# First full version of the fused GCN2 and LSTM kernel: adjacency counts by one-hot matmuls, a ring of eight PSUM banks shared by all dense stages, and a looped recurrence over 1250 steps

A Trainium2 kernel in raw Bass, reviewed for correctness before it was run.

## The reference

~~~python
import numpy as np
import jax
import jax.numpy as jnp
def _softmax(x, axis=-1):
    return jax.nn.softmax(x, axis=axis)
def _gelu(x):
    return jax.nn.gelu(x, approximate=True)
def _silu(x):
    return jax.nn.silu(x)
def _sigmoid(x):
    return jax.nn.sigmoid(x)
def _layernorm(x, axis=-1, eps=1e-05):
    m = jnp.mean(x, axis=axis, keepdims=True)
    v = jnp.var(x, axis=axis, keepdims=True)
    return (x - m) / jnp.sqrt(v + eps)
def _scatter_add(tgt, idx, src, axis=0):
    return tgt.at[idx].add(src)
def _segment_sum(src, seg, n):
    return jax.ops.segment_sum(src, seg, n)
kernel_name = 'mk_gnn_ffn_d1_gnn_r8_aaa181'
def setup_inputs(seed: int=0):
    np.random.seed(seed)
    _w = jnp.asarray
    def _rec_inputs():
        import jax
        import jax.numpy as jnp
        _gk = jax.random.key(seed)
        x = -6.415e-05 + 1 * jax.random.normal(jax.random.fold_in(_gk, 1), (1250, 512), jnp.float32)
        src = jax.random.randint(jax.random.fold_in(_gk, 2), (20000,), 0, 1250, jnp.int32)
        dst = jnp.minimum((1250 * jax.random.uniform(jax.random.fold_in(_gk, 3), (20000,)) ** 2.0).astype(jnp.int32), 9999)
        _o = jnp.argsort(dst, stable=True)
        src = src[_o]
        dst = dst[_o]
        return (x, src, dst)
    x, src, dst = _rec_inputs()
    def _L0_gnn_setup():
        import jax, jax.numpy as jnp
        import numpy as np
        N, E, D_IN, D_H = (2500, 40000, 512, 512)
        ALPHA = 0.1
        LAMBDA = 1.0
        def _gcn2_layer(h, h0, src, dst, norm, w1, w2, b, layer):
            beta = float(np.log(LAMBDA / layer + 1.0))
            x = h * norm
            agg = jax.ops.segment_sum(x[src], dst, num_segments=h.shape[0])
            agg = agg * norm
            f = agg * (1.0 - ALPHA)
            f0 = h0 * ALPHA
            rst = (1.0 - beta) * f + beta * (f @ w1) + (1.0 - beta) * f0 + beta * (f0 @ w2) + b
            return jax.nn.relu(rst)
        key = jax.random.key(seed)
        ks = jax.random.split(key, 12)
        feat = jax.random.normal(ks[0], (N, D_IN), dtype=jnp.float32)
        src = jax.random.randint(ks[1], (E,), 0, N, dtype=jnp.int32)
        dst = jax.random.randint(ks[2], (E,), 0, N, dtype=jnp.int32)
        s = 0.05
        fc_w = jax.random.normal(ks[3], (D_H, D_IN), dtype=jnp.float32) * s
        fc_b = jax.random.normal(ks[4], (D_H,), dtype=jnp.float32) * s
        w1_1 = jax.random.normal(ks[5], (D_H, D_H), dtype=jnp.float32) * s
        w2_1 = jax.random.normal(ks[6], (D_H, D_H), dtype=jnp.float32) * s
        b_1 = jax.random.normal(ks[7], (D_H,), dtype=jnp.float32) * s
        w1_2 = jax.random.normal(ks[8], (D_H, D_H), dtype=jnp.float32) * s
        w2_2 = jax.random.normal(ks[9], (D_H, D_H), dtype=jnp.float32) * s
        b_2 = jax.random.normal(ks[10], (D_H,), dtype=jnp.float32) * s
        return {'feat': feat, 'src': src, 'dst': dst, 'fc_w': fc_w, 'fc_b': fc_b, 'w1_1': w1_1, 'w2_1': w2_1, 'b_1': b_1, 'w1_2': w1_2, 'w2_2': w2_2, 'b_2': b_2}
    _L0_gnn_all = _L0_gnn_setup()
    _L0_gnn_in = {k: v for k, v in _L0_gnn_all.items() if k in ('fc_w', 'fc_b', 'w1_1', 'w2_1', 'b_1', 'w1_2', 'w2_2', 'b_2')}
    del _L0_gnn_all
    def _L0_ffn_setup():
        import jax, jax.numpy as jnp
        import numpy as np
        INPUT_SIZE = 512
        HIDDEN_SIZE = 512
        key = jax.random.key(seed)
        ks = jax.random.split(key, 9)
        B, T, I, H = (64, 512, INPUT_SIZE, HIDDEN_SIZE)
        scale = 1.0 / np.sqrt(I + H)
        x = jax.random.normal(ks[0], (B, T, I), dtype=jnp.float32)
        def lin(kw, kb):
            W = jax.random.uniform(kw, (I + H, H), minval=-scale, maxval=scale, dtype=jnp.float32)
            b = jax.random.uniform(kb, (H,), minval=-scale, maxval=scale, dtype=jnp.float32)
            return (W, b)
        W_f, b_f = lin(ks[1], ks[2])
        W_i, b_i = lin(ks[3], ks[4])
        W_c, b_c = lin(ks[5], ks[6])
        W_o, b_o = lin(ks[7], ks[8])
        return {'x': x, 'W_f': W_f, 'b_f': b_f, 'W_i': W_i, 'b_i': b_i, 'W_c': W_c, 'b_c': b_c, 'W_o': W_o, 'b_o': b_o}
    _L0_ffn_all = _L0_ffn_setup()
    _L0_ffn_in = {k: v for k, v in _L0_ffn_all.items() if k in ('W_f', 'b_f', 'W_i', 'b_i', 'W_c', 'b_c', 'W_o', 'b_o')}
    del _L0_ffn_all
    return {'x': x, 'src': src, 'dst': dst, 'L0_gnn_fc_w': _L0_gnn_in['fc_w'], 'L0_gnn_fc_b': _L0_gnn_in['fc_b'], 'L0_gnn_w1_1': _L0_gnn_in['w1_1'], 'L0_gnn_w2_1': _L0_gnn_in['w2_1'], 'L0_gnn_b_1': _L0_gnn_in['b_1'], 'L0_gnn_w1_2': _L0_gnn_in['w1_2'], 'L0_gnn_w2_2': _L0_gnn_in['w2_2'], 'L0_gnn_b_2': _L0_gnn_in['b_2'], 'L0_ffn_W_f': _L0_ffn_in['W_f'], 'L0_ffn_b_f': _L0_ffn_in['b_f'], 'L0_ffn_W_i': _L0_ffn_in['W_i'], 'L0_ffn_b_i': _L0_ffn_in['b_i'], 'L0_ffn_W_c': _L0_ffn_in['W_c'], 'L0_ffn_b_c': _L0_ffn_in['b_c'], 'L0_ffn_W_o': _L0_ffn_in['W_o'], 'L0_ffn_b_o': _L0_ffn_in['b_o']}
def reference(x, src, dst, L0_gnn_fc_w, L0_gnn_fc_b, L0_gnn_w1_1, L0_gnn_w2_1, L0_gnn_b_1, L0_gnn_w1_2, L0_gnn_w2_2, L0_gnn_b_2, L0_ffn_W_f, L0_ffn_b_f, L0_ffn_W_i, L0_ffn_b_i, L0_ffn_W_c, L0_ffn_b_c, L0_ffn_W_o, L0_ffn_b_o):
    import jax
    import jax.numpy as jnp
    def _L0_gnn_ref(feat, src, dst, fc_w, fc_b, w1_1, w2_1, b_1, w1_2, w2_2, b_2):
        import jax, jax.numpy as jnp
        import numpy as np
        N, E, D_IN, D_H = (2500, 40000, 512, 512)
        ALPHA = 0.1
        LAMBDA = 1.0
        def _gcn2_layer(h, h0, src, dst, norm, w1, w2, b, layer):
            beta = float(np.log(LAMBDA / layer + 1.0))
            x = h * norm
            agg = jax.ops.segment_sum(x[src], dst, num_segments=h.shape[0])
            agg = agg * norm
            f = agg * (1.0 - ALPHA)
            f0 = h0 * ALPHA
            rst = (1.0 - beta) * f + beta * (f @ w1) + (1.0 - beta) * f0 + beta * (f0 @ w2) + b
            return jax.nn.relu(rst)
        n = feat.shape[0]
        h = feat @ fc_w.T + fc_b
        deg = jax.ops.segment_sum(jnp.ones_like(dst, dtype=h.dtype), dst, num_segments=n)
        norm = jnp.clip(deg, 1.0, None) ** (-0.5)
        norm = norm[:, None]
        res = _gcn2_layer(h, h, src, dst, norm, w1_1, w2_1, b_1, layer=1)
        out = _gcn2_layer(res, h, src, dst, norm, w1_2, w2_2, b_2, layer=2)
        return out
    def _L0_ffn_ref(x, W_f, b_f, W_i, b_i, W_c, b_c, W_o, b_o):
        import jax, jax.numpy as jnp
        import numpy as np
        INPUT_SIZE = 512
        HIDDEN_SIZE = 512
        B, T, I = x.shape
        H = W_f.shape[1]
        h0 = jnp.zeros((B, H), dtype=x.dtype)
        c0 = jnp.zeros((B, H), dtype=x.dtype)
        def step(carry, x_t):
            h_prev, c_prev = carry
            combined = jnp.concatenate((x_t, h_prev), axis=1)
            f_t = jax.nn.sigmoid(combined @ W_f + b_f)
            i_t = jax.nn.sigmoid(combined @ W_i + b_i)
            c_tilde = jnp.tanh(combined @ W_c + b_c)
            c_t = f_t * c_prev + i_t * c_tilde
            o_t = jax.nn.sigmoid(combined @ W_o + b_o)
            h_t = o_t * jnp.tanh(c_t)
            return ((h_t, c_t), h_t)
        _, hs = jax.lax.scan(step, (h0, c0), jnp.swapaxes(x, 0, 1))
        return jnp.swapaxes(hs, 0, 1)
    x = x + _L0_gnn_ref(_layernorm(x, axis=-1), src, dst, L0_gnn_fc_w, L0_gnn_fc_b, L0_gnn_w1_1, L0_gnn_w2_1, L0_gnn_b_1, L0_gnn_w1_2, L0_gnn_w2_2, L0_gnn_b_2)
    x = x + _L0_ffn_ref(_layernorm(x, axis=-1)[None], L0_ffn_W_f, L0_ffn_b_f, L0_ffn_W_i, L0_ffn_b_i, L0_ffn_W_c, L0_ffn_b_c, L0_ffn_W_o, L0_ffn_b_o)[0]
    return x
_drawn_inputs = setup_inputs
def setup_inputs(seed=0):
    import zlib
    import numpy as np
    out = dict(_drawn_inputs(seed))
    spreads = {}
    factors = {'L0_gnn_fc_b': 3.595,
     'L0_gnn_w2_1': 5.481,
     'L0_gnn_b_1': 3.331,
     'L0_ffn_W_f': 4.816,
     'L0_ffn_b_f': 64.0,
     'L0_ffn_W_i': 2.897,
     'L0_ffn_b_i': 64.0,
     'L0_ffn_b_c': 7.274,
     'L0_ffn_W_o': 2.81,
     'L0_ffn_b_o': 61.563}
    for name, (base, spread) in spreads.items():
        noise = np.random.default_rng([zlib.crc32(name.encode()), seed]).standard_normal(out[name].shape)
        drawn = base * np.exp(spread * noise) if base else spread * noise
        out[name] = jnp.asarray(drawn.astype(out[name].dtype))
    for name, factor in factors.items():
        out[name] = (out[name] * factor).astype(out[name].dtype)
    return out
~~~

## The kernel

A first version; none has passed the check yet.

The kernel turns the edge list into a dense count matrix by multiplying bf16 one-hot rows on the TensorEngine, so that both message-passing sums become plain matmuls against `adj`. Every later PSUM use outside the recurrence takes a number from the table `counts`, and the number gives its bank and the values to wait for on `filled` and `emptied`. After the two GCN2 layers the residual is normalized again, the input half of all four LSTM gates is computed in one pass, and the recurrence runs as a hardware loop. One SBUF arena is reused across phases to hold everything on chip.

~~~python
from contextlib import ExitStack
import math
import concourse.bass as bass
from concourse import mybir
F32 = mybir.dt.float32
BF16 = mybir.dt.bfloat16
I32 = mybir.dt.int32
I16 = mybir.dt.int16
ALU = mybir.AluOpType
ACT = mybir.ActivationFunctionType
P = 128
BANKS = 8
BANK = 512
ALPHA = 0.1
LAMBDA = 1.0
EPS = 1e-5
def gnn_lstm_kernel(nc, x, src, dst, fc_w, fc_b, w1_1, w2_1, b_1, w1_2, w2_2, b_2,
                    W_f, b_f, W_i, b_i, W_c, b_c, W_o, b_o, out):
    N, D = x.shape
    E = src.shape[0]
    K = D // P
    R = 125
    T = N // R
    ET = E // R
    CT = 5
    CHUNKS = ET // CT
    G = 4 * K
    NBLK = [(a, min(BANK, N - a)) for a in range(0, N, BANK)]
    B = len(NBLK)
    assert T * R == N and ET * R == E and CHUNKS * CT == ET and CHUNKS % 2 == 0 and T % 2 == 0
    with ExitStack() as ctx:
        def sb(name, shape, dt=F32):
            return ctx.enter_context(nc.sbuf_tensor(name, shape, dt))
        def sem(name):
            return ctx.enter_context(nc.semaphore(name))
        X_AT = 0
        ROWS_AT = X_AT + T * D
        GW_AT = ROWS_AT + T * D
        A_AT = GW_AT + 6 * K * D
        COL_AT = A_AT + T * N
        END = COL_AT + 3 * K * N
        arena = sb("arena", [P, END])
        def region(at, n, parts=P):
            return arena[0:parts, at:at + n]
        xr = region(X_AT, T * D, R).rearrange("p (t d) -> p t d", t=T)
        rows = region(ROWS_AT, T * D, R).rearrange("p (t d) -> p t d", t=T)
        gw = [region(GW_AT + n * K * D, K * D).rearrange("p (k d) -> p k d", k=K) for n in range(6)]
        fcw, fct, w11, w21, w12, w22 = gw
        adj = region(A_AT, T * N, R).rearrange("p (t n) -> p t n", t=T)
        colA, h0T, aggT = [region(COL_AT + n * K * N, K * N).rearrange("p (k n) -> p k n", k=K)
                           for n in range(3)]
        OH = CT * N // 2
        hot = [[region(COL_AT + (2 * b + s) * OH, OH, R).bitcast(BF16).rearrange("p (t n) -> p t n", t=CT)
                for s in range(2)] for b in range(2)]
        AT = COL_AT + 4 * OH
        iota = region(AT, N // 2, R).bitcast(I16)
        edge_i = [region(AT + N // 2 + s * ET, ET, R).bitcast(I32) for s in range(2)]
        edge_f = [region(AT + N // 2 + (2 + s) * ET, ET, R) for s in range(2)]
        assert AT + N // 2 + 4 * ET <= END
        zT = region(ROWS_AT, G * N).rearrange("p (g n) -> p g n", g=G)
        WX_AT = COL_AT - G * D
        assert ROWS_AT + G * N <= WX_AT
        wx = region(WX_AT, G * D).rearrange("p (k g d) -> p k g d", k=K, g=4)
        wh = region(COL_AT + K * N, G * D).rearrange("p (k g d) -> p k g d", k=K, g=4)
        hT = region(WX_AT, K * N).rearrange("p (k n) -> p k n", k=K)
        ident = sb("ident", [P, P])
        ones = sb("ones", [P, P])
        norm_b = sb("norm_b", [P, N])
        norm_c = sb("norm_c", [P, T])
        bias_r = sb("bias_r", [3 * K + G, P])
        bias = sb("bias", [P, 3 * K + G])
        stats = sb("stats", [P, T, 6])
        mv = sb("mv", [P, T, 2])
        rstd = sb("rstd", [P, T])
        cell = sb("cell", [P, K])
        h_now = sb("h_now", [P, K])
        z_now = sb("z_now", [P, G])
        gates = sb("gates", [P, G])
        ig = sb("ig", [P, K])
        fc = sb("fc", [P, K])
        tc = sb("tc", [P, K])
        ps = ctx.enter_context(nc.psum_tensor("ps", [P, BANKS, BANK], F32))
        edges_in = sem("edges_in")
        x_in = sem("x_in")
        w_in = sem("w_in")
        bias_in = sem("bias_in")
        wx_in = sem("wx_in")
        wh_in = sem("wh_in")
        stored = sem("stored")
        consts = sem("consts")
        edges_f = sem("edges_f")
        hot_ready = sem("hot_ready")
        counted = sem("counted")
        added = sem("added")
        filled = [sem(f"filled{b}") for b in range(BANKS)]
        emptied = [sem(f"emptied{b}") for b in range(BANKS)]
        chained = sem("chained")
        stat_ready = sem("stat_ready")
        var_ready = sem("var_ready")
        std_ready = sem("std_ready")
        root_ready = sem("root_ready")
        norm_ready = sem("norm_ready")
        cell_step = sem("cell_step")
        hT_ready = sem("hT_ready")
        folded = sem("folded")
        h_ready = sem("h_ready")
        gates_ready = sem("gates_ready")
        z_ready = sem("z_ready")
        act_ready = sem("act_ready")
        c_ready = sem("c_ready")
        tc_ready = sem("tc_ready")
        ln_rows = sem("ln_rows")
        counts = {"bias": 1, "fct": K, "deg": B, "norm": 1, "xT": T, "h0": K * B, "h0r": T,
                  "agg1": K * B, "res1": K * B, "res1r": T, "agg2": K * B, "res2": K * B,
                  "res2r": T, "x2T": T, "z": G * B, "out": T}
        first, at = {}, 0
        for name, c in counts.items():
            first[name] = at
            at += c
        def bank(stage, i):
            return ps[:, (first[stage] + i) % BANKS, :]
        def wait_filled(eng, stage, i):
            n = first[stage] + i
            eng.wait_ge(filled[n % BANKS], n // BANKS + 1)
        def wait_emptied(eng, stage, i):
            n = first[stage] + i
            eng.wait_ge(emptied[n % BANKS], n // BANKS + 1)
        def wait_bank(eng, stage, i):
            n = first[stage] + i
            if n >= BANKS:
                eng.wait_ge(emptied[n % BANKS], n // BANKS)
        def fill(ins, stage, i):
            ins.then_inc(filled[(first[stage] + i) % BANKS], 1)
        def empty(ins, stage, i):
            ins.then_inc(emptied[(first[stage] + i) % BANKS], 1)
        block = ctx.enter_context(nc.Block())
        @block.sync
        def _(sp):
            for s, e in ((0, src), (1, dst)):
                sp.dma_start(edge_i[s], e.rearrange("(p t) -> p t", p=R)).then_inc(edges_in, 16)
            sp.dma_start(xr, x.rearrange("(t p) d -> p t d", p=R)).then_inc(x_in, 16)
            at = 0
            for b in (fc_b, b_1, b_2, b_f, b_i, b_o, b_c):
                sp.dma_start(bias_r[at:at + K, :], b.rearrange("(k p) -> k p", p=P)).then_inc(bias_in, 16)
                at += K
            for to, w in ((fcw, fc_w), (w11, w1_1), (w21, w2_1), (w12, w1_2), (w22, w2_2)):
                sp.dma_start(to, w.rearrange("(k p) d -> p k d", p=P)).then_inc(w_in, 16)
            for i in range(K * B - BANKS, K * B):
                wait_emptied(sp, "agg2", i)
            for g, w in enumerate((W_f, W_i, W_o, W_c)):
                sp.dma_start(wx[:, :, g, :], w[0:D, :].rearrange("(k p) d -> p k d", p=P)).then_inc(wx_in, 16)
            for i in range(K * B - BANKS, K * B):
                wait_emptied(sp, "res2", i)
            for g, w in enumerate((W_f, W_i, W_o, W_c)):
                sp.dma_start(wh[:, :, g, :], w[D:2 * D, :].rearrange("(k p) d -> p k d", p=P)).then_inc(wh_in, 16)
            out_v = out.rearrange("(t p) d -> p t d", p=R)
            for t in range(T):
                wait_emptied(sp, "out", t)
                sp.dma_start(out_v[:, t, :], xr[:, t, :]).then_inc(stored, 16)
            sp.wait_ge(stored, 16 * T)
        @block.gpsimd
        def _(pool):
            nc.gpsimd.iota(iota, [[1, N]], base=0, channel_multiplier=0).then_inc(consts, 1)
            nc.gpsimd.memset(ident[:, :], 0.0).then_inc(consts, 1)
            nc.gpsimd.memset(ones[:, :], 1.0).then_inc(consts, 1)
            pool.wait_ge(consts, 3)
            nc.gpsimd.affine_select(out=ident[:, :], in_=ident[:, :], compare_op=ALU.not_equal, fill=1.0,
                                    base=0, pattern=[[-1, P]], channel_multiplier=1).then_inc(consts, 1)
        @block.tensor
        def _(pe):
            def count_chunk(c, b):
                pe.wait_ge(hot_ready, c + 1)
                with pe.Fori(0, T // 2) as mp:
                    for half in range(2):
                        m = mp * 2 + half
                        pe.wait_ge(added, c * T + m + 1)
                        for t in range(CT):
                            for n, (a, w) in enumerate(NBLK):
                                mm = nc.tensor.matmul(ps[0:R, B * half + n, 0:w],
                                                      hot[b][0][:, t, bass.ds(m * R, R)],
                                                      hot[b][1][:, t, a:a + w],
                                                      start=(t == 0), stop=(t == CT - 1))
                        mm.then_inc(counted, 1)
            with pe.Fori(0, CHUNKS // 2) as cp:
                count_chunk(cp * 2, 0)
                count_chunk(cp * 2 + 1, 1)
            pe.wait_ge(consts, 4)
            pe.wait_ge(added, CHUNKS * T + 2)
            pe.wait_ge(bias_in, 16 * 7)
            fill(nc.tensor.transpose(bank("bias", 0)[:, 0:3 * K + G], bias_r[:, :], ident[0:3 * K + G, 0:3 * K + G]),
                 "bias", 0)
            pe.wait_ge(w_in, 16 * 5)
            for o in range(K):
                for i in range(K):
                    mm = nc.tensor.transpose(bank("fct", o)[:, i * P:(i + 1) * P], fcw[:, o, i * P:(i + 1) * P],
                                             ident[:, :])
                fill(mm, "fct", o)
            for n, (a, w) in enumerate(NBLK):
                wait_bank(pe, "deg", n)
                for s in range(T):
                    mm = nc.tensor.matmul(bank("deg", n)[:, 0:w], ones[0:R, :], adj[:, s, a:a + w],
                                          start=(s == 0), stop=(s == T - 1))
                fill(mm, "deg", n)
            def to_columns(stage):
                for t in range(T):
                    wait_bank(pe, stage, t)
                    for k in range(K):
                        mm = nc.tensor.transpose(bank(stage, t)[:, k * R:(k + 1) * R],
                                                 rows[:, t, k * P:(k + 1) * P], ident[0:R, 0:R])
                    fill(mm, stage, t)
            def to_rows(stage, cols, ready):
                for i in ready:
                    wait_emptied(pe, *i)
                for t in range(T):
                    wait_bank(pe, stage, t)
                    for k in range(K):
                        mm = nc.tensor.transpose(bank(stage, t)[0:R, k * P:(k + 1) * P],
                                                 cols[:, k, t * R:(t + 1) * R], ident[:, :])
                    fill(mm, stage, t)
            def dense(stage, pairs):
                for f in range(K):
                    for n, (a, w) in enumerate(NBLK):
                        wait_bank(pe, stage, f * B + n)
                        for j, (wt, cols) in enumerate(pairs):
                            for k in range(K):
                                mm = nc.tensor.matmul(bank(stage, f * B + n)[:, 0:w], wt[:, k, f * P:(f + 1) * P],
                                                      cols[:, k, a:a + w], start=(j + k == 0),
                                                      stop=(j == len(pairs) - 1 and k == K - 1))
                        fill(mm, stage, f * B + n)
            def gather(stage, before):
                for f in range(K):
                    for n, (a, w) in enumerate(NBLK):
                        wait_bank(pe, stage, f * B + n)
                        for s in range(T):
                            if f + n == 0:
                                wait_emptied(pe, before, s)
                            mm = nc.tensor.matmul(bank(stage, f * B + n)[:, 0:w], rows[:, s, f * P:(f + 1) * P],
                                                  adj[:, s, a:a + w], start=(s == 0), stop=(s == T - 1))
                        fill(mm, stage, f * B + n)
            pe.wait_ge(ln_rows, T)
            to_columns("xT")
            wait_bank(pe, "norm", 0)
            pe.wait_ge(norm_ready, 1)
            for t in range(T):
                mm = nc.tensor.transpose(bank("norm", 0)[0:R, t:t + 1], norm_b[0:1, t * R:(t + 1) * R],
                                         ident[0:1, 0:1])
            fill(mm, "norm", 0)
            for t in range(T):
                wait_emptied(pe, "xT", t)
            dense("h0", [(fct, colA)])
            to_rows("h0r", h0T, [("h0", i) for i in range(K * B)])
            gather("agg1", "h0r")
            pe.wait_ge(folded, 4 * (1 + K))
            for i in range(K * B):
                wait_emptied(pe, "agg1", i)
            dense("res1", [(w11, aggT), (w21, h0T)])
            to_rows("res1r", colA, [("res1", i) for i in range(K * B)])
            gather("agg2", "res1r")
            for i in range(K * B):
                wait_emptied(pe, "agg2", i)
            dense("res2", [(w12, aggT), (w22, h0T)])
            to_rows("res2r", colA, [("res2", i) for i in range(K * B)])
            pe.wait_ge(ln_rows, 2 * T)
            to_columns("x2T")
            pe.wait_ge(wx_in, 16 * 4)
            for t in range(T):
                wait_emptied(pe, "x2T", t)
            for g in range(G):
                for n, (a, w) in enumerate(NBLK):
                    wait_bank(pe, "z", g * B + n)
                    for k in range(K):
                        mm = nc.tensor.matmul(bank("z", g * B + n)[:, 0:w],
                                              wx[:, k, g // K, (g % K) * P:(g % K + 1) * P],
                                              colA[:, k, a:a + w], start=(k == 0), stop=(k == K - 1))
                    fill(mm, "z", g * B + n)
            pe.wait_ge(wh_in, 16 * 4)
            for i in range(G * B - BANKS, G * B):
                wait_emptied(pe, "z", i)
            with pe.Fori(0, N) as t:
                pe.wait_ge(h_ready, t + 2)
                for g in range(G):
                    for k in range(K):
                        mm = nc.tensor.matmul(ps[:, 0, g:g + 1], wh[:, k, g // K, (g % K) * P:(g % K + 1) * P],
                                              h_now[:, k:k + 1], start=(k == 0), stop=(k == K - 1))
                mm.then_inc(gates_ready, 1)
            pe.wait_ge(hT_ready, N)
            to_rows("out", hT, [])
        @block.scalar
        def _(act):
            def roots(n):
                act.wait_ge(var_ready, n)
                nc.scalar.activation(rstd[0:R, :], rstd[0:R, :], ACT.Sqrt).then_inc(std_ready, 1)
            def columns_out(stage, to, func, b):
                for f in range(K):
                    for n, (a, w) in enumerate(NBLK):
                        wait_filled(act, stage, f * B + n)
                        empty(nc.scalar.activation(to[:, f, a:a + w], bank(stage, f * B + n)[:, 0:w], func,
                                                   bias=bias[:, b + f:b + f + 1]), stage, f * B + n)
            roots(1)
            for n in range(B):
                wait_emptied(act, "deg", n)
            nc.scalar.activation(norm_b[:, :], norm_b[:, :], ACT.Sqrt).then_inc(root_ready, 1)
            wait_emptied(act, "bias", 0)
            columns_out("h0", h0T, ACT.Identity, 0)
            columns_out("res1", colA, ACT.Relu, K)
            columns_out("res2", colA, ACT.Relu, 2 * K)
            roots(2)
            for t in range(T):
                wait_filled(act, "x2T", t)
                empty(nc.scalar.copy(colA[:, :, t * R:(t + 1) * R],
                                     bank("x2T", t)[:, 0:K * R].rearrange("p (k r) -> p k r", k=K)), "x2T", t)
            for g in range(0, G, 2):
                for n, (a, w) in enumerate(NBLK):
                    wait_filled(act, "z", g * B + n)
                    empty(nc.scalar.activation(zT[:, g, a:a + w], bank("z", g * B + n)[:, 0:w], ACT.Identity,
                                               bias=bias[:, 3 * K + g:3 * K + g + 1]), "z", g * B + n)
            with act.Fori(0, N) as t:
                act.wait_ge(z_ready, t + 1)
                nc.scalar.activation(gates[:, 0:3 * K], z_now[:, 0:3 * K], ACT.Sigmoid).then_inc(act_ready, 1)
                nc.scalar.activation(gates[:, 3 * K:G], z_now[:, 3 * K:G], ACT.Tanh).then_inc(act_ready, 1)
                act.wait_ge(c_ready, t + 1)
                nc.scalar.activation(tc[:, :], cell[:, :], ACT.Tanh).then_inc(tc_ready, 1)
        @block.vector
        def _(dve):
            link_n = [0]
            def link(ins):
                link_n[0] += 1
                ins.then_inc(chained, 1)
                dve.wait_ge(chained, link_n[0])
            def hot_rows(c, b):
                for s in range(2):
                    for t in range(CT):
                        ins = nc.vector.tensor_scalar(hot[b][s][:, t, :], iota,
                                                      edge_f[s][:, bass.ds(c * CT + t, 1)], None, ALU.is_equal)
                ins.then_inc(hot_ready, 1)
            def add_counts(c):
                with dve.Fori(0, T // 2) as mp:
                    for half in range(2):
                        m = mp * 2 + half
                        dve.wait_ge(counted, c * T + m + 1)
                        to = adj[:, bass.ds(m, 1), :].rearrange("p o n -> p (o n)")
                        got = ps[0:R, B * half:B * half + B, :].rearrange("p b n -> p (b n)")[:, 0:N]
                        nc.vector.tensor_tensor(to, to, got, ALU.add).then_inc(added, 1)
            def normalize(n):
                for t in range(T):
                    nc.vector.bn_stats(stats[0:R, t, :], xr[:, t, :]).then_inc(stat_ready, 1)
                dve.wait_ge(stat_ready, T * n)
                for t in range(T):
                    ins = nc.vector.bn_aggr(mv[0:R, t, :], stats[0:R, t, :])
                link(ins)
                nc.vector.tensor_scalar(rstd[0:R, :], mv[0:R, :, 1], EPS, None, ALU.add).then_inc(var_ready, 1)
                dve.wait_ge(std_ready, n)
                link(nc.vector.reciprocal(rstd[0:R, :], rstd[0:R, :]))
                for t in range(T):
                    nc.vector.tensor_scalar(rows[:, t, :], xr[:, t, :], mv[0:R, t, 0:1], rstd[0:R, t:t + 1],
                                            ALU.subtract, ALU.mult).then_inc(ln_rows, 1)
            def rows_out(stage):
                for t in range(T):
                    wait_filled(dve, stage, t)
                    empty(nc.vector.tensor_scalar(rows[:, t, :], bank(stage, t)[0:R, :], norm_c[0:R, t:t + 1],
                                                  None, ALU.mult), stage, t)
            def sums_out(stage):
                for f in range(K):
                    for n, (a, w) in enumerate(NBLK):
                        wait_filled(dve, stage, f * B + n)
                        empty(nc.vector.scalar_tensor_tensor(
                            out=aggT[:, f, a:a + w], in0=bank(stage, f * B + n)[:, 0:w], scalar=1.0 - ALPHA,
                            in1=norm_b[:, a:a + w], op0=ALU.mult, op1=ALU.mult), stage, f * B + n)
            dve.wait_ge(edges_in, 32)
            for s in range(2):
                nc.vector.tensor_copy(edge_f[s], edge_i[s]).then_inc(edges_f, 1)
            for s in range(2):
                nc.vector.memset(adj[:, s * T // 2:(s + 1) * T // 2, :], 0.0).then_inc(added, 1)
            dve.wait_ge(consts, 3)
            dve.wait_ge(edges_f, 2)
            hot_rows(0, 0)
            dve.wait_ge(x_in, 16)
            normalize(1)
            dve.wait_ge(added, 2)
            with dve.Fori(0, CHUNKS // 2 - 1) as cp:
                hot_rows(cp * 2 + 1, 1)
                add_counts(cp * 2)
                hot_rows(cp * 2 + 2, 0)
                add_counts(cp * 2 + 1)
            hot_rows(CHUNKS - 1, 1)
            add_counts(CHUNKS - 2)
            add_counts(CHUNKS - 1)
            wait_filled(dve, "bias", 0)
            empty(nc.vector.tensor_copy(bias[:, :], bank("bias", 0)[:, 0:3 * K + G]), "bias", 0)
            for o in range(K):
                wait_filled(dve, "fct", o)
                empty(nc.vector.tensor_copy(fct[:, :, o * P:(o + 1) * P],
                                            bank("fct", o).rearrange("p (k d) -> p k d", k=K)), "fct", o)
            for n, (a, w) in enumerate(NBLK):
                wait_filled(dve, "deg", n)
                empty(nc.vector.tensor_scalar(norm_b[:, a:a + w], bank("deg", n)[:, 0:w], 1.0, None, ALU.max),
                      "deg", n)
            dve.wait_ge(root_ready, 1)
            nc.vector.reciprocal(norm_b[:, :], norm_b[:, :]).then_inc(norm_ready, 1)
            for t in range(T):
                wait_filled(dve, "xT", t)
                empty(nc.vector.tensor_copy(colA[:, :, t * R:(t + 1) * R],
                                            bank("xT", t)[:, 0:K * R].rearrange("p (k r) -> p k r", k=K)), "xT", t)
            wait_filled(dve, "norm", 0)
            ins = nc.vector.tensor_copy(norm_c[0:R, :], bank("norm", 0)[0:R, 0:T])
            empty(ins, "norm", 0)
            wait_emptied(dve, "norm", 0)
            dve.wait_ge(w_in, 16 * 5)
            n = 0
            for layer, pair in ((1, (w11, w21)), (2, (w12, w22))):
                beta = math.log(LAMBDA / layer + 1.0)
                for w, c in zip(pair, (1.0, ALPHA)):
                    nc.vector.tensor_scalar(w, w, c * beta, None, ALU.mult).then_inc(folded, 1)
                    n += 1
                    dve.wait_ge(folded, n)
                    for k in range(K):
                        d = w[:, k, k * P:(k + 1) * P]
                        nc.vector.scalar_tensor_tensor(out=d, in0=ident[:, :], scalar=c * (1.0 - beta), in1=d,
                                                       op0=ALU.mult, op1=ALU.add).then_inc(folded, 1)
                        n += 1
            dve.wait_ge(norm_ready, 1)
            rows_out("h0r")
            sums_out("agg1")
            rows_out("res1r")
            sums_out("agg2")
            for t in range(T):
                wait_filled(dve, "res2r", t)
                empty(nc.vector.tensor_tensor(xr[:, t, :], xr[:, t, :], bank("res2r", t)[0:R, :], ALU.add),
                      "res2r", t)
            for t in range(T):
                wait_emptied(dve, "res2r", t)
            normalize(2)
            for g in range(1, G, 2):
                for n, (a, w) in enumerate(NBLK):
                    wait_filled(dve, "z", g * B + n)
                    empty(nc.vector.tensor_scalar(zT[:, g, a:a + w], bank("z", g * B + n)[:, 0:w],
                                                  bias[:, 3 * K + g:3 * K + g + 1], None, ALU.add),
                          "z", g * B + n)
            nc.vector.memset(cell[:, :], 0.0).then_inc(h_ready, 1)
            nc.vector.memset(h_now[:, :], 0.0).then_inc(h_ready, 1)
            dve.wait_ge(h_ready, 2)
            for i in range(G * B - BANKS, G * B):
                wait_emptied(dve, "z", i)
            with dve.Fori(0, N) as t:
                dve.wait_ge(gates_ready, t + 1)
                z_t = zT[:, :, bass.ds(t, 1)].rearrange("p g o -> p (g o)")
                nc.vector.tensor_tensor(z_now[:, :], z_t, ps[:, 0, 0:G], ALU.add).then_inc(z_ready, 1)
                dve.wait_ge(act_ready, t * 2 + 2)
                nc.vector.tensor_tensor(ig[:, :], gates[:, K:2 * K], gates[:, 3 * K:G], ALU.mult).then_inc(cell_step, 1)
                nc.vector.tensor_tensor(fc[:, :], gates[:, 0:K], cell[:, :], ALU.mult).then_inc(cell_step, 1)
                dve.wait_ge(cell_step, t * 2 + 2)
                nc.vector.tensor_tensor(cell[:, :], ig[:, :], fc[:, :], ALU.add).then_inc(c_ready, 1)
                dve.wait_ge(tc_ready, t + 1)
                dve.wait_ge(c_ready, t + 1)
                nc.vector.tensor_tensor(h_now[:, :], gates[:, 2 * K:3 * K], tc[:, :], ALU.mult).then_inc(h_ready, 1)
                h_t = hT[:, :, bass.ds(t, 1)].rearrange("p k o -> p (k o)")
                nc.vector.tensor_tensor(h_t, gates[:, 2 * K:3 * K], tc[:, :], ALU.mult).then_inc(hT_ready, 1)
            for t in range(T):
                wait_filled(dve, "out", t)
                empty(nc.vector.tensor_tensor(xr[:, t, :], xr[:, t, :], bank("out", t)[0:R, :], ALU.add), "out", t)
_INS = ["x", "src", "dst", "L0_gnn_fc_w", "L0_gnn_fc_b", "L0_gnn_w1_1", "L0_gnn_w2_1", "L0_gnn_b_1",
        "L0_gnn_w1_2", "L0_gnn_w2_2", "L0_gnn_b_2", "L0_ffn_W_f", "L0_ffn_b_f", "L0_ffn_W_i", "L0_ffn_b_i",
        "L0_ffn_W_c", "L0_ffn_b_c", "L0_ffn_W_o", "L0_ffn_b_o"]
def kernel(**inputs):
    import numpy as np
    import concourse.bacc as bacc
    from concourse import mybir as mb
    from concourse.bass_utils import run_bass_kernel_spmd
    nc = bacc.Bacc("TRN2", target_bir_lowering=False, num_devices=1)
    arrays, args = {}, []
    for name in _INS:
        a = np.ascontiguousarray(inputs[name])
        arrays[f"in_{name}"] = a
        args.append(nc.dram_tensor(f"in_{name}", a.shape, mb.dt.from_np(a.dtype), kind="ExternalInput").ap())
    out = nc.dram_tensor("out_0", inputs["x"].shape, mb.dt.float32, kind="ExternalOutput").ap()
    gnn_lstm_kernel(nc, *args, out)
    return run_bass_kernel_spmd(nc, [arrays], core_ids=[0]).results[0]["out_0"]
~~~

## The check

The check is the build for the chip, then a run in the instruction-level simulator with its race detector on. The run must end, and the outputs must be finite and agree with the reference within bounds. The ways it can end:

A. it passes
B. a data race: two accesses to the same memory (SBUF, PSUM or DRAM) that nothing orders, a PSUM bank conflict among them
C. a semaphore race: a wait that different increments can meet, or an increment or clear that is not ordered with a wait and can change what the wait sees
D. deadlock or hang: instructions wait on each other for ever, whether the build finds the cycle, the simulator stops, or the run times out
E. NaN or inf turns up in an output or on the way
F. wrong values: finite, but they differ from the reference by more than the check allows
G. a read of memory that was never written or still holds another tile's data, or an access out of bounds
H. the build refuses the kernel: no space, an operand or instruction that the hardware rules do not allow, or a check of the builder such as low-precision accumulation
I. the chip stops the program with an error

## The review, before the run

Sizes: N=1250, K=4, R=125, T=10, ET=160, CHUNKS=32, G=16, B=3.

**SBUF space.** The arena ends at 50028 floats, or 200112 bytes per partition. The other tensors add about 7.3 KB, giving roughly 207.4 KB. That is under the approximately 208 KiB (212992 bytes) which the Trainium skill's SBUF page calls usable. The one-hot buffers, `iota` and the edge arrays use 13765 of the 15000 column floats. `zT` ends at 25120, below `WX_AT` = 26836.

**Counting loop.** With n = c*T+m, bank group n%2 was last drained by add n-2. The two memsets and n-1 adds make `added` equal n+1, which is what `pe.wait_ge(added, c * T + m + 1)` asks for. T is even, so parity carries over between chunks. `counted` matches at 320 and the final wait at 322. Each `hot` buffer is rewritten only after `add_counts` has seen its chunk finish. The read-modify-write of one `adj` row ten adds later is ordered through PE. Safe.

**Normalization.** `stat_ready`, `link`, `var_ready` and `std_ready` order each step, and ACT runs `roots(1)` first. Safe.

**Constants and loads.** `consts` reaches 3 before `affine_select` and 4 after it. Each shared DMA semaphore is awaited only at its full total (32, 16, 112, 80, 64). Safe.

**Layouts.** `fct[d, i, o]` is the transpose of `fc_w`. `adj[p, m, j]` counts edges from node m*125+p to j, which matches the row layout of `x`. The bias order f, i, o, c matches the gate order. Folding (1-beta)I + beta*W with ALPHA is right.

**The bank ring.** This deserves the least trust, because its arithmetic holds only if PE uses the banks in the order of `counts`. The numbers are:
- bias 0, fct 1..4, deg 5..7
- norm 8, xT 9..18, h0 19..30

The table puts `"norm": 1` before `"xT": T`. The PE program does the opposite: it runs `to_columns("xT")` first, and only then `wait_bank(pe, "norm", 0)` and the norm transposes.

Follow bank 0 through this:
- bias is n=0. DVE empties it, so `emptied[0]` = 1.
- xT tiles 0..6 are n=9..15, on banks 1..7. Each needs `emptied` >= 1, which fct and deg supply. They pass.
- xT tile 7 is n=16, on bank 0. `eng.wait_ge(emptied[n % BANKS], n // BANKS)` asks for `emptied[0]` >= 2.

By the numbering, the second increment of `emptied[0]` is meant to come from `empty(ins, "norm", 0)` on DVE. DVE reaches that line after its own xT loop, and it needs norm to be filled. PE fills norm after the xT loop in which it is standing.

DVE stops as well. At xT tile 7 `wait_filled` wants `filled[0]` >= 3, and the value is 1. ACT adds nothing to bank 0 before h0, and h0 needs PE. ACT therefore waits at `columns_out("h0", ...)`. SP, once its loads are issued, waits on agg2. No engine can move.

The DVE order (xT, then norm) agrees with PE. Only the numbering in `counts` disagrees, and with T=10 the xT stage is long enough to wrap onto norm's bank.

**Later stages, if reached.** All other stages run in table order. `wx` is loaded after agg2 drains, and `wh` after res2 drains. The loop values for `h_ready` (t+2), `act_ready` (2t+2) and `cell_step` (2t+2) agree with their increments.

**Could something fail sooner?** The build must accept register-valued waits, a dynamic scalar column `edge_f[s][:, bass.ds(c * CT + t, 1)]` and a dynamic stationary slice. They look regular, but no line here proves them. No unordered access turned up before the stall. Every `hot` element, `adj` row and PSUM column that is read has been written first.

Chances: A 3%, B 4%, C 3%, D 79%, E 1%, F 2%, G 1%, H 6%, I 1%.

Forecast: D.

## The result

The version deadlocked.

~~~text
DeadlockException: Deadlock detected!
simulate(): machine quiescent with 45 timeline(s) still parked — deadlock:
  core 0 I-1713: parked on SemWait { wait: SyncWait { sync_type: semaphore, id: 115, ant_name: Some("filled3"), wait_mode: sem_ge_imm, wait_value: Some(3), wait_reg: None }, receive_overhead_ns: 8 }
  core 0 I-1715: parked on DeviceAcquire { device: Engine { engine: Activation, component: WAIT_STAGE }, role: OTHER, parts: DeviceParts { mask: 65535, mode: 0 } }
  core 0 I-1717: parked on DeviceAcquire { device: Engine { engine: Activation, component: WAIT_STAGE }, role: OTHER, parts: DeviceParts { mask: 65535, mode: 0 } }
  core 0 I-1719: parked on DeviceAcquire { device: Engine { engine: Activation, component: WAIT_STAGE }, role: OTHER, parts: DeviceParts { mask: 65535, mode: 0 } }
  core 0 I-1721: parked on DeviceAcquire { device: Engine { engine: Activation, component: WAIT_STAGE }, role: OTHER, parts: DeviceParts { mask: 65535, mode: 0 } }
  core 0 I-1723: parked on DeviceAcquire { device: Engine { engine: Activation, component: WAIT_STAGE }, role: OTHER, parts: DeviceParts { mask: 65535, mode: 0 } }
  core 0 I-1725: parked on DeviceAcquire { device: Engine { engine: Activation, component: WAIT_STAGE }, role: OTHER, parts: DeviceParts { mask: 65535, mode: 0 } }
  core 0 I-1727: parked on DeviceAcquire { device: Engine { engine: Activation, component: WAIT_STAGE }, role: OTHER, parts: DeviceParts { mask: 65535, mode: 0 } }
  core 0 I-1729: parked on DeviceAcquire { device: Engine { engine: Activation, component: WAIT_STAGE }, role: OTHER, parts: DeviceParts { mask: 65535, mode: 0 } }
  core 0 I-1737: parked on DeviceAcquire { device: Engine { engine: Activation, component: ISSUE_QUEUE }, role: OTHER, parts: DeviceParts { mask: 65535, mode: 0 } }
  core 0 I-2277: parked on SemWait { wait: SyncWait { sync_type: semaphore, id: 112, ant_name: Some("filled0"), wait_mode: sem_ge_imm, wait_value: Some(3), wait_reg: None }, receive_overhead_ns: 7 }
  core 0 I-2279: parked on DeviceAcquire { device: Engine { engine: DVE, component: WAIT_STAGE }, role: OTHER, parts: DeviceParts { mask: 65535, mode: 0 } }
  core 0 I-2281: parked on DeviceAcquire { device: Engine { engine: DVE, component: WAIT_STAGE }, role: OTHER, parts: DeviceParts { mask: 65535, mode: 0 } }
  core 0 I-2283: parked on DeviceAcquire { device: Engine { engine: DVE, component: WAIT_STAGE }, role: OTHER, parts: DeviceParts { mask: 65535, mode: 0 } }
  core 0 I-2285: parked on DeviceAcquire { device
~~~

## The repair

A later version passed the same check. Against the failing version:

~~~diff
--- before.py
+++ after.py
@@ -110,7 +110,7 @@
         c_ready = sem("c_ready")
         tc_ready = sem("tc_ready")
         ln_rows = sem("ln_rows")
-        counts = {"bias": 1, "fct": K, "deg": B, "norm": 1, "xT": T, "h0": K * B, "h0r": T,
+        counts = {"bias": 1, "fct": K, "deg": B, "xT": T, "norm": 1, "h0": K * B, "h0r": T,
                   "agg1": K * B, "res1": K * B, "res1r": T, "agg2": K * B, "res2": K * B,
                   "res2r": T, "x2T": T, "z": G * B, "out": T}
         first, at = {}, 0
@@ -169,10 +169,10 @@
         @block.tensor
         def _(pe):
             def count_chunk(c, b):
-                pe.wait_ge(hot_ready, c + 1)
                 with pe.Fori(0, T // 2) as mp:
                     for half in range(2):
                         m = mp * 2 + half
+                        pe.wait_ge(hot_ready, c + 1)
                         pe.wait_ge(added, c * T + m + 1)
                         for t in range(CT):
                             for n, (a, w) in enumerate(NBLK):
~~~

## Which parts matter

Each of these was run through the same check:

- only the part of the repair at lines 113 to 113 (from `counts = {"bias": 1, "fct": K, "deg": B, "norm": 1, "xT": T, "h0": K *`) of the failing version: passed the check
- only the part of the repair at lines 172 to 172 (from `pe.wait_ge(hot_ready, c + 1)`) of the failing version: read memory that it had not written, or went out of bounds ("RuntimeError: Attempt to read data for sbuf tensor arena (id: 6) accessed memory that's uninitialized")
- only the part of the repair at lines 176 to 176 (from `pe.wait_ge(added, c * T + m + 1)`) of the failing version: deadlocked, as before

## Why

**The fault.** Two places give an order for the `norm` and `xT` stages, and they disagree. The table has `"norm": 1, "xT": T`, so `norm` is n=8 and `xT` is n=9 to 18. In the PE program `to_columns("xT")` stands first and `wait_bank(pe, "norm", 0)` with the norm transposes stands after it. The DVE program agrees with PE: the `xT` copy loop, then `wait_filled(dve, "norm", 0)`.

**The arithmetic.** `bank`, `fill`, `empty` and the waits all take their numbers from n.
- Bank 0 serves bias (n=0), norm (n=8) and xT tile 7 (n=9+7=16).
- xT tiles 0 to 6 (n=9 to 15) use banks 1 to 7 and need one `emptied` each, which fct and deg supply.
- xT tile 7 makes PE wait for `emptied[0]` >= 16//8 = 2. The bias copy has given 1.

**The cycle, in code order.** On PE, the waiter is tile 7 inside `to_columns("xT")`; the norm fill stands later. On DVE, the copy of tile 7 stands first; `empty(ins, "norm", 0)`, the intended second increment of `emptied[0]`, stands later. PE thus waits for an increment that DVE can give only once tile 7 is filled: the next ones on bank 0 in its program are the copy of that tile and then norm's. DVE waits in that loop for PE's tile 7.

**The message.** `filled0` with `wait_value: Some(3)` belongs to n=16 alone, since n//8+1 = 3 on bank 0 only there, so I-2277 is DVE waiting for xT tile 7. `filled3` with value 3 belongs to n=19, the first `h0` tile, so I-1713 is ACT in `columns_out("h0", ...)`, a bystander held up by PE. The printed message is cut before any PE line, so PE's wait on `emptied0` is derived from the code, not read from the tool.

**The repair.** The change at line 113 swaps the two entries, and alone it passed. xT becomes n=8 to 17 and norm n=18; `h0` stays at 19.
- xT tile 0 takes bank 0 after the bias copy.
- xT tile 8 (n=16) needs `emptied[0]` >= 2, which the copy of xT tile 0 gives.
- norm uses bank 2 and needs `emptied[2]` >= 2, which fct (n=2) and xT tile 2 (n=10) give.

Each `wait_bank` of these two stages now counts on copies of bank uses that PE and DVE both place earlier. That is a cure: no wait was dropped, and each still asks for the full count of its own bank.

**The other change.** Moving `pe.wait_ge(hot_ready, c + 1)` into the inner loop has nothing to do with the deadlock.
- Adding it inside alone deadlocked as before.
- Removing it outside alone failed with an uninitialised read of `arena`. The code explains this: PE's first matmul is then held only by `added` >= 1, which the first `adj` memset meets, and that memset stands before `hot_rows(0, 0)`. The message does not name the region, so this is inference.

Moving norm before xT on PE alone would leave the cycle, because DVE would still empty norm after its xT loop. Moving it on both engines should also work by the same counts. Neither was run.

The evidence does not settle why the `hot_ready` wait was moved.

## On a chip

The program would hang on a chip too, because PE and DVE would each wait for a semaphore value that only later instructions of the other can bring about. This rests on the code's counts and on the Trainium skill's page "Debugging Trainium Hangs", which lists an unsatisfiable set of semaphore waits as a cause of hangs; no chip run is shown.

## The review in hindsight

The review was right in both letter and cause. The deciding step was to test the ring against the issue order: "its arithmetic holds only if PE uses the banks in the order of `counts`", then to number the stages and walk bank 0 through them.

It derived the DVE wait before the run: "At xT tile 7 `wait_filled` wants `filled[0]` >= 3, and the value is 1." The tool shows the wait for 3 on `filled0`; it does not print the current value. Its statement that ACT stops at `columns_out("h0", ...)` matches `filled3` >= 3, which is n=19.

Its diagnosis "Only the numbering in `counts` disagrees" is borne out by the run in which line 113 alone passed. It also placed the trouble in the length of xT: with T=10 the stage wraps onto norm's bank, whereas seven tiles would have ended at n=15. It called the counting loop safe, and the same run bears that out with the `hot_ready` wait left outside the inner loop.

## What to carry to other kernels

Where bank numbers and semaphore thresholds come from one table of stages, compare the table's order with the order in which the producer and the consumer really run those stages. Then take each wait that wraps round the ring and find the increment it counts on: if that increment stands later in the programs than the wait, the engines can stop for good. Do this above all for a short stage listed beside a long one, since a single swapped entry was enough here and swapping it back alone passed.
